# A change to a kernel

A Trainium2 kernel in raw Bass. Each change is traced through the code before it is run; then its result is given, and at the end why.

## The inputs

From the reference program:

~~~python
kernel_name = 'mk_adaln_d1_jaxref_r4_9c84b6'
~~~

The reference program's inputs, by name, type and shape:

~~~text
L0_attn_X: float32 [4, 512, 512]
L0_attn_W_in: float32 [1536, 512]
L0_attn_b_in: float32 [1536]
L0_attn_W_out: float32 [512, 512]
L0_attn_b_out: float32 [512]
L0_ffn_gate_w: float32 [64, 512]
L0_ffn_gu_w: float32 [64, 256, 512]
L0_ffn_dp_w: float32 [64, 512, 128]
L0_ffn_sh_gate_w: float32 [128, 512]
L0_ffn_sh_up_w: float32 [128, 512]
L0_ffn_sh_down_w: float32 [512, 128]
L0_ffn_sh_gate1_w: float32 [1, 512]
L0_c: float32 [4, 512]
L0_wmod: float32 [512, 3072]
~~~

## The kernel

This version passes the check below. Parts that the changes do not touch are left out, as marked.

~~~python
from contextlib import ExitStack
import numpy as np
import concourse.bass as bass
from concourse import mybir
ALU = mybir.AluOpType
ACT = mybir.ActivationFunctionType
F32 = mybir.dt.float32
BF16 = mybir.dt.bfloat16
I32 = mybir.dt.int32
U32 = mybir.dt.uint32
P = 128
BATCH = 4
SEQ = 512
D = 512
KC = D // P
TPB = SEQ // P
TOKENS = BATCH * SEQ
TILES = TOKENS // P
ROT = D // 2
HALF = ROT // 2
EXPERTS = 64
TOPK = 8
INNER = 128
EV = EXPERTS + 1
GU = 2 * INNER
WROW = KC * GU + D
WSLOTS = 4
SLOT_COLS = TOKENS // P
PAIRS = TOKENS * TOPK
XW = D + EXPERTS
EXPERT_TILES = TOKENS * TOPK // P + EXPERTS
PLAN = EXPERT_TILES + 8
ROUND = 8
AHEAD = 5
YBUFS = 4
ROUNDS = EXPERT_TILES // ROUND
assert AHEAD <= ROUND == PLAN - EXPERT_TILES
DUMMY_COL = EV * SLOT_COLS
BACK = 4
BY_PE = 6
NMOD = 6
LN_EPS = 1e-5
NEG = -3.0e38
ROOT_GUESS = 1.8348545e-20
C_ID, C_TRI, C_TRI65, C_FLAT = 0, 128, 256, 256 + EV
CONSTS = C_FLAT + PLAN
class Tally:
    def __init__(self, sem, start=0):
        self.sem, self.start, self.n = sem, start, 0
    def mark(self, ins):
        ins.then_inc(self.sem, 1)
        self.n += 1
        return self.start + self.n
def build(nc, x_in, w_in, b_col, b_row, w_out, b_out, gates, experts, c_t, w_mod, tables, rope_rows,
          rope_cols, out):
    slots = nc.dram_tensor("slot_table", [P * EXPERTS * SLOT_COLS, 1], I32)
    h2_rows = nc.dram_tensor("h2_rows", [TOKENS, XW], F32)
    y_rows = nc.dram_tensor("y_rows", [PAIRS, D], F32)
    mod_rows = nc.dram_tensor("mod_rows", [BATCH, NMOD * D], F32)
    ctx = ExitStack()
    with ctx:
        def sb(name, shape, dt=F32):
            return ctx.enter_context(nc.sbuf_tensor(name, shape, dt))
        def sem(name):
            return ctx.enter_context(nc.semaphore(name))
        x = sb("x", [P, TILES * D])
        front = sb("front", [P, KC * NMOD * D])
        region = [front[:, i * KC * D:(i + 1) * KC * D] for i in range(NMOD)]
        wmod = [region[i].rearrange("p (k d) -> p k d", k=KC) for i in (0, 3, 4, 1, 2, 5)]
        hT = region[0].rearrange("p (k s) -> p k s", k=KC)
# ... lines 71 to 80 left out
        wqkv = sb("wqkv", [P, KC * 3 * D])
# ... lines 82 to 92 left out
        rows_b = sb("rows_b", [P, 2, D])
        rows_g = sb("rows_g", [P, BATCH, D])
        gate_w = sb("gate_w", [P, KC, EV])
        const = sb("const", [P, CONSTS])
        ident = const[:, C_ID:C_ID + P]
        tri_bf = sb("tri_bf", [P, P], BF16)
        ones_bf = sb("ones_bf", [P, P], BF16)
        ones1 = sb("ones1", [P, 1])
        tbl = sb("tbl", [P, DUMMY_COL + 1], I32)
        pair = sb("pair", [P, TILES, TOPK], I32)
        first_col = sb("first_col", [P, EXPERTS], I32)
        bqc = sb("bqc", [P, KC])
        cT = sb("cT", [P, KC * BATCH])
        silu_c = sb("silu_c", [P, KC * BATCH])
        firstc = sb("firstc", [P, 2 * KC * BATCH])
        secondc = sb("secondc", [P, 2 * KC * BATCH])
        stats = sb("stats", [P, TPB, 6])
        mean_var = sb("mean_var", [P, TPB, 2])
        rstd = sb("rstd", [P, TPB])
        shift = sb("shift", [P, TPB])
# ... lines 113 to 151 left out
        rounds_f = sb("rounds_f", [1, 1])
        rounds_i = sb("rounds_i", [1, 1], I32)
        xg = [front[:, i * XW:(i + 1) * XW] for i in range(ROUND)]
        gid = sb("gid", [P, ROUND], I32)
        sid = sb("sid", [P, ROUND], I32)
        wgt = sb("wgt", [P, ROUND])
        xT = [h2T[:, i, :].rearrange("p (k t) -> p k t", k=KC) for i in range(4)]
        act, inter, iT = ([region[5][:, (2 * j + i) * P:(2 * j + i + 1) * P] for i in range(2)] for j in range(3))
        yb = [region[4][:, i * D:(i + 1) * D] for i in range(YBUFS)]
        back = [(front[:, i * TOPK * D:(i + 1) * TOPK * D] if i < 3 else wqkv[:, 0:TOPK * D])
                .rearrange("p (k d) -> p k d", k=TOPK) for i in range(BACK)]
        modr = [h2[0:BATCH, 0:3, :], h2T[0:BATCH, 0:3, :]]
        bout_r = h2[0:BATCH, 3, :]
        first = [h2T[0:BATCH, 3, :], shared_inter[0:BATCH, :]]
        mod_t = [shared_w[0:BATCH, i * D:(i + 1) * D] for i in range(3)]
        bank = [ctx.enter_context(nc.psum_tensor(f"bank{i}", [P, 512], F32)) for i in range(8)]
        mod_bank = [bank[m][0:BATCH, :] for m in (0, 1, 4, 6, 7, 0)]
        s_const = sem("s_const")
        s_small = sem("s_small")
        s_wmod = [sem(f"s_wmod{i}") for i in range(NMOD)]
        s_x0 = sem("s_x0")
        s_x1 = sem("s_x1")
        s_xrest = sem("s_xrest")
        s_win = [sem("s_win_q"), sem("s_win_kv")]
        s_att = sem("s_att")
        s_late = sem("s_late")
        s_modw = sem("s_modw")
        s_rows_a = sem("s_rows_a")
        s_rows_b = sem("s_rows_b")
        s_rows_g = sem("s_rows_g")
        s_prefill = sem("s_prefill")
        s_h2w = sem("s_h2w")
        s_scat = [sem("s_scat0"), sem("s_scat1")]
        s_tbl = [sem(f"s_tbl{i}") for i in range(4)]
        s_fill = sem("s_fill")
        s_silu = sem("s_silu")
        s_mod = sem("s_mod")
        s_modv = sem("s_modv")
        s_modT = sem("s_modT")
        s_modr = sem("s_modr")
        s_first = sem("s_first")
# ... lines 193 to 255 left out
        s_sid = sem("s_sid")
# ... lines 257 to 265 left out
        s_y = sem("s_y")
        s_sc = [sem(f"s_sc{i}") for i in range(YBUFS)]
        s_fl = [[sem(f"s_fl{i}a"), sem(f"s_fl{i}b")] for i in range(BACK)]
        s_ft = sem("s_ft")
        s_fm = sem("s_fm")
        s_fo = sem("s_fo")
        s_out = sem("s_out")
        x_view = x_in.rearrange("(b i p) d -> b p i d", i=TPB, p=P)
        out_view = out.rearrange("(g p) d -> p g d", p=P)
        x_tiles = x[:, :].rearrange("p (g d) -> p g d", g=TILES)
        h2_view = h2_rows[:, 0:D].rearrange("(b i p) d -> b p i d", i=TPB, p=P)
        w_view = h2_rows[:, D:XW].rearrange("(b i p) e -> b p i e", i=TPB, p=P)
        y_view = y_rows[:, :].rearrange("(g p k) d -> g p k d", p=P, k=TOPK)
        def x_at(g):
            return x[:, bass.ds(g * D, D)]
        def mod_row(m, b):
            return mod_rows[b, m * D:(m + 1) * D].unsqueeze(0).to_broadcast([P, D])
        def apart(eng):
            eng.nop(nofuse=True)
        LAST = BATCH - 1
        HT = TPB // 2
        def finish_h2(eng, b, tiles=range(TPB)):
            eng.wait_ge(s_rows_b, 32 * (b + 1))
            eng.wait_ge(s_tpC, KC * (b + 1))
            for i in tiles:
                eng.tensor_tensor(h2[:, i, :], h2[:, i, :], rows_b[:, 0, :], ALU.mult).then_inc(s_h2m, 1)
                eng.wait_ge(s_h2m, TPB * b + i + 1)
                eng.tensor_tensor(h2[:, i, :], h2[:, i, :], rows_b[:, 1, :], ALU.add).then_inc(s_h2, 1)
        def rounds_used(eng):
            return eng.value_load(rounds_i[0:1, 0:1], min_val=0, max_val=ROUNDS - 1) + 1
        block = ctx.enter_context(nc.Block())
        @block.sync
        def _(sp):
            sp.dma_start(cT[:, :], c_t).then_inc(s_small, 16)
            sp.dma_start(bqc[:, :], b_col).then_inc(s_small, 16)
            sp.dma_start(bout_r, b_out.to_broadcast([BATCH, D])).then_inc(s_small, 16)
            def load_wmod(m):
                sp.dma_start(wmod[m], w_mod[:, :, m * D:(m + 1) * D]).then_inc(s_wmod[m], 16)
# ... lines 304 to 308 left out
            sp.dma_start(win[:, :, D:3 * D], w_in[:, :, D:3 * D]).then_inc(s_win[1], 16)
            sp.dma_start(bias_kv[:, :, :], b_row.unsqueeze(0).to_broadcast([P, 2, D])).then_inc(s_att, 16)
            sp.dma_start(kcos[:, :, :], rope_rows[0]).then_inc(s_att, 16)
            sp.dma_start(ksin[:, :, :], rope_rows[1]).then_inc(s_att, 16)
# ... lines 313 to 317 left out
            def load_rows_a(b):
                for m in range(3):
                    sp.dma_start(rows_a[:, m, :], mod_row(m, b)).then_inc(s_rows_a, 16)
            def load_rows_b(b):
                for m in range(2):
                    sp.dma_start(rows_b[:, m, :], mod_row(3 + m, b)).then_inc(s_rows_b, 16)
            def store_rows(half):
                sp.wait_ge(s_modr, half + 1)
                sp.dma_start(mod_rows[:, :].rearrange("b (m d) -> b m d", m=NMOD)[:, 3 * half:3 * half + 3, :],
                             modr[half]).then_inc(s_modw, 16)
                sp.wait_ge(s_modw, 16 * (half + 1))
# ... lines 329 to 333 left out
            for b in range(2, BATCH):
                sp.dma_start(x_tiles[:, b * TPB:(b + 1) * TPB, :], x_view[b]).then_inc(s_xrest, 16)
            store_rows(1)
            load_rows_b(0)
            for b in range(BATCH):
                sp.dma_start(rows_g[:, b, :], mod_row(5, b)).then_inc(s_rows_g, 16)
            sp.dma_start(shared_w[:, :], experts[0]).then_inc(s_shw, 16)
            sp.wait_ge(s_fill, 3)
            sp.dma_start(slots[:, :].rearrange("(p c) w -> p (c w)", p=P), tbl[:, 0:EXPERTS * SLOT_COLS]).then_inc(s_prefill, 16)
            def next_rows_a(b):
                sp.wait_ge(s_woa, KC * b)
                sp.wait_ge(s_res, TPB * b)
                load_rows_a(b)
            for b in range(BATCH):
                if b + 1 < BATCH:
                    next_rows_a(b + 1)
                sp.wait_ge(s_h2, TPB * (b + 1))
                sp.dma_start(h2_view[b], h2[:, :, :]).then_inc(s_h2w, 16)
                sp.wait_ge(s_wt, b + 1)
# ... lines 353 to 355 left out
            def load_w(e):
                slot = (e & (WSLOTS - 1)) * WROW
                sp.dma_start(wqkv[:, bass.ds(slot, WROW)], experts[bass.ds(e, 1)].rearrange("o p w -> (o p) w")).then_inc(s_w, 16)
            for e in range(1, WSLOTS + 1):
                if e > 1:
                    sp.wait_ge(s_w, 16 * (e - 1))
                load_w(e)
            for done in s_scat:
                sp.wait_ge(done, 16 * TOPK * TILES // 2)
            for i in range(4):
                n = EXPERTS * SLOT_COLS // 4
# ... lines 367 to 369 left out
            with sp.Fori(WSLOTS + 1, EV) as e:
                done = sp.value_load(cum_i[0:1, bass.ds(e - WSLOTS, 1)], min_val=1, max_val=EXPERT_TILES)
                sp.wait_ge(s_d, done)
                apart(sp)
                sp.wait_ge(s_w, 16 * e - 16)
                apart(sp)
                load_w(e)
            sp.wait_ge(s_w, 16 * EXPERTS)
            used = rounds_used(sp)
            for landed in s_sc:
                sp.wait_ge(landed, used * (16 * ROUND // YBUFS))
            apart(sp)
            def read_back(g):
                for h in range(2):
                    ks = slice(h * TOPK // 2, (h + 1) * TOPK // 2)
                    sp.dma_start(back[g % BACK][:, ks, :], y_view[g, :, ks, :]).then_inc(s_fl[g % BACK][h], 16)
            for g in range(BACK):
                read_back(g)
            for g in range(TILES):
                sp.wait_ge(s_fo, g + 1)
                if g + BACK < TILES:
                    read_back(g + BACK)
                sp.dma_start(out_view[:, g:g + 1, :], x_tiles[:, g:g + 1, :]).then_inc(s_out, 16)
            sp.wait_ge(s_out, 16 * TILES)
        @block.gpsimd
        def _(pool):
            pool.iota(tbl[:, :], pattern=[[0, DUMMY_COL + 1]], base=PAIRS, channel_multiplier=0).then_inc(s_fill, 1)
            pool.iota(pair[:, :, :], pattern=[[P * TOPK, TILES], [1, TOPK]], base=0, channel_multiplier=TOPK).then_inc(s_fill, 1)
            pool.iota(first_col[:, :], pattern=[[SLOT_COLS, EXPERTS]], base=0, channel_multiplier=0).then_inc(s_fill, 1)
            PRES = 2 * TPB
            def residual(b, tiles=range(TPB)):
                for i in tiles:
                    t = Tally(s_pres, PRES * b + 2 * i)
                    g = x_at(b * TPB + i)
                    pool.wait_ge(s_rows_a, 48 * (b + 1))
                    pool.wait_ge(s_xn, TPB * b + i + 1)
                    if i:
                        pool.wait_ge(s_res, TPB * b + i)
                    elif b:
                        pool.wait_ge(s_res, TPB * b)
                    apart(pool)
                    a = t.mark(pool.tensor_tensor(pool_t, xn[:, i, :], rows_a[:, 1, :], ALU.mult))
                    c = t.mark(pool.tensor_tensor(g, g, rows_a[:, 2, :], ALU.add))
                    pool.wait_ge(s_pres, c)
                    apart(pool)
                    pool.tensor_tensor(g, g, pool_t, ALU.add).then_inc(s_res, 1)
            def scatter(b, first, last):
                pool.wait_ge(s_place, b + 1)
                for n in range(first, last):
                    i, k = n // TOPK, n % TOPK
                    if b == LAST and n == HT * TOPK:
                        pool.wait_ge(s_place, b + 2)
                    pool.indirect_dma_start(
                        out=slots[:, :], out_offset=bass.IndirectOffsetOnAxis(ap=place[b % 2][:, i, k:k + 1], axis=0),
                        in_=pair[:, b * TPB + i, k:k + 1], in_offset=None).then_inc(s_scat[b % 2], 16)
            residual(0)
            head = 12
            for b in range(BATCH):
                if b + 1 < BATCH:
# ... lines 429 to 436 left out
                    if b == 0:
                        pool.wait_ge(s_prefill, 16)
                        pool.wait_ge(s_fill, 3)
                    scatter(b, 0, head)
                else:
# ... lines 442 to 448 left out
                    scatter(b - 1, head + 15, TOPK * TPB)
                    scatter(b, 0, TOPK * TPB)
            pool.wait_ge(s_tbl[0], 16)
            pool.wait_ge(s_plan, 2)
# ... lines 453 to 455 left out
            def gather(t, s):
                if not (isinstance(t, int) and t < ROUND):
                    pool.wait_ge(s_T, t - ROUND + 1)
                    pool.wait_ge(s_wgt, t - ROUND + 1)
                apart(pool)
                pool.indirect_dma_start(
                    out=xg[s], out_offset=None, in_=h2_rows[:, :],
                    in_offset=bass.IndirectOffsetOnAxis(ap=gid[:, s:s + 1], axis=0),
                    bounds_check=TOKENS - 1, oob_is_err=False).then_inc(s_xg[s], 16)
            def put_rows(t, s):
                pool.wait_ge(s_sid, t + 1)
                pool.wait_ge(s_y, t + 1)
                apart(pool)
                pool.indirect_dma_start(
                    out=y_rows[:, :], out_offset=bass.IndirectOffsetOnAxis(ap=sid[:, s:s + 1], axis=0),
                    in_=yb[s % YBUFS], in_offset=None, bounds_check=PAIRS - 1,
                    oob_is_err=False).then_inc(s_sc[s % YBUFS], 16)
            for n in range(AHEAD):
                pool.wait_ge(s_gid, n + 1)
                gather(n, n)
            def round_pool(r):
                for s in range(ROUND):
                    n = s + AHEAD
                    pool.wait_ge(s_gid, r * ROUND + n + 1)
                    gather(r * ROUND + n, n % ROUND)
                    put_rows(r * ROUND + s, s)
            round_pool(0)
            used = rounds_used(pool)
            with pool.Fori(1, ROUNDS) as r:
                with pool.If(r < used):
                    round_pool(r)
            for n in range(AHEAD):
                pool.wait_ge(s_xg[n], used * 16 + 16)
        @block.scalar
        def _(sc):
            sc.wait_ge(s_small, 48)
            sc.activation(silu_c[:, :], cT[:, :], ACT.Silu).then_inc(s_silu, 1)
            def norm1(b):
                sc.wait_ge(s_mv, b + 1)
                if b:
                    sc.wait_ge(s_tpA, KC * b)
                    sc.wait_ge(s_res, TPB * b)
                for i in range(TPB):
                    sc.activation(xn[:, i, :], x_at(b * TPB + i), ACT.Identity, bias=shift[:, i:i + 1],
                                  scale=rstd[:, i:i + 1]).then_inc(s_xn, 1)
            def turned_h(b, part=range(KC)):
                sc.wait_ge(s_modv, 1)
                if b:
                    sc.wait_ge(s_q, KC * b)
                for c in part:
                    sc.wait_ge(s_tpA, KC * b + c + 1)
                    at = c * BATCH + b
                    sc.activation(hT[:, c, :], bank[c % 2][:, :], ACT.Identity, bias=firstc[:, at:at + 1],
                                  scale=firstc[:, KC * BATCH + at:KC * BATCH + at + 1]).then_inc(s_hT, 1)
            def key_norms(b, tiles=range(TPB)):
                for i in tiles:
                    sc.wait_ge(s_kro, TPB * b + i + 1)
                    if i == 0 and b:
                        sc.wait_ge(s_rn, b)
                    if i == 0 and b >= 2:
                        sc.wait_ge(s_shi, b - 1)
                    if i or b:
                        sc.wait_ge(s_ksq, TPB * b + i)
                    sc.activation(square_junk, kb, ACT.Square, accum_out=ksq[:, i:i + 1]).then_inc(s_ksq, 1)
            def take_q(b, part=range(KC)):
                if b:
                    sc.wait_ge(s_o, TPB * b)
                for c in part:
                    sc.wait_ge(s_q, KC * b + c + 1)
                    sc.activation(qT[:, c, :], bank[4 + c % 2][:, :], ACT.Identity,
                                  bias=bqc[:, c:c + 1]).then_inc(s_qT, 1)
            def norm2(b):
                if b:
                    sc.wait_ge(s_h2w, 16 * b)
                sc.wait_ge(s_mv2, b + 1)
                for i in range(TPB):
                    sc.activation(h2[:, i, :], x_at(b * TPB + i), ACT.Identity, bias=shift2[:, i:i + 1],
                                  scale=rstd2[:, i:i + 1]).then_inc(s_xn2, 1)
            def turned_h2(b, part=range(KC)):
                if b:
                    sc.wait_ge(s_shg, b)
                else:
                    sc.wait_ge(s_modw, 32)
                for c in part:
                    sc.wait_ge(s_tpC, KC * b + c + 1)
                    at = c * BATCH + b
                    sc.activation(h2T[:, c, :], bank[c % 2][:, :], ACT.Identity, scale=secondc[:, at:at + 1],
                                  bias=secondc[:, KC * BATCH + at:KC * BATCH + at + 1]).then_inc(s_h2T, 1)
            def norm2_half(b, j):
                if j == 0:
                    sc.wait_ge(s_h2w, 16 * b)
                sc.wait_ge(s_mv2, b + 1 + j)
                for i in range(HT * j, HT * j + HT):
                    sc.activation(h2[:, i, :], x_at(b * TPB + i), ACT.Identity, bias=shift2[:, i:i + 1],
                                  scale=rstd2[:, i:i + 1]).then_inc(s_xn2, 1)
            def turned_h2_half(b, j):
                sc.wait_ge(s_shg, b)
                for c in range(KC):
                    sc.wait_ge(s_tpC, KC * b + 2 * j + c // 2 + 1)
                    at = c * BATCH + b
                    sc.activation(h2T[:, c, HT * P * j:HT * P * (j + 1)],
                                  bank[c // 2][:, HT * P * (c % 2):HT * P * (c % 2 + 1)], ACT.Identity,
                                  scale=secondc[:, at:at + 1],
                                  bias=secondc[:, KC * BATCH + at:KC * BATCH + at + 1]).then_inc(s_h2T, 1)
            def exponents(b):
                if b:
                    sc.wait_ge(s_wt, b)
                sc.wait_ge(s_top, b + 1)
                for i in range(TPB):
                    sc.activation(etop[:, i, :], logit[:, i, 1:EV], ACT.Exp, bias=ntop[:, i:i + 1]).then_inc(s_ex, 1)
                if b:
                    sc.wait_ge(s_gate, b)
                sc.activation(esh[:, :], logit[:, :, 0], ACT.Exp, scale=-1.0).then_inc(s_ex, 1)
            def shared_silu(b):
                sc.wait_ge(s_shg, b + 1)
                if b:
                    sc.wait_ge(s_shi, b)
                sc.wait_ge(s_ksq, TPB * min(b + 2, BATCH))
                sc.activation(shared_act[:, :], bank[2][:, :], ACT.Silu).then_inc(s_shs, 1)
# ... lines 575 to 602 left out
            def take_x(t, s):
                sc.wait_ge(s_T, t + 1)
                if not (isinstance(t, int) and t < 4):
                    sc.wait_ge(s_G, t - 3)
                sc.activation(h2T[:, s % 4, :], bank[s % 2][:, :], ACT.Copy).then_inc(s_xT, 1)
            def silu(t, s):
                sc.wait_ge(s_G, t + 1)
                if not (isinstance(t, int) and t < 2):
                    sc.wait_ge(s_in, t - 1)
                sc.activation(act[s % 2], bank[2 + s % 2][:, 0:INNER], ACT.Silu).then_inc(s_sl, 1)
            def own_pairs(t, r, s):
                col = sc.value_load(plan[0:1, 0, bass.ds(t, 1)], min_val=0, max_val=DUMMY_COL)
                if not (isinstance(t, int) and t < ROUND):
                    sc.wait_ge(s_in, t - ROUND + 1)
                    sc.wait_ge(s_sc[s % YBUFS], 16 * (ROUND // YBUFS) * r + 16 * (s // YBUFS - 1))
                e = ((col >> (SLOT_COLS.bit_length() - 1)) + (EXPERTS - 1)) & (EXPERTS - 1)
                sc.activation(wgt[:, s:s + 1], xg[s][:, bass.ds(e + D, 1)], ACT.Copy).then_inc(s_wgt, 1)
                sc.activation(sid[:, s:s + 1], tbl[:, bass.ds(col, 1)], ACT.Copy).then_inc(s_sid, 1)
            def round_act(r):
                for s in range(ROUND):
                    take_x(r * ROUND + s + 1, s + 1)
                    own_pairs(r * ROUND + s, r, s)
                    silu(r * ROUND + s, s)
            take_x(0, 0)
            sc.wait_ge(s_plan, 2)
            for i in range(4):
                sc.wait_ge(s_tbl[i], 16)
# ... lines 630 to 635 left out
        def _(ve):
            def step(t, ins):
                ve.wait_ge(t.sem, t.mark(ins))
# ... lines 639 to 642 left out
            ve.memset(seen[:, TPB, :], 0.0).then_inc(s_cst, 1)
            def one_over_root(t, n, to, last, cols=slice(0, TPB)):
                step(t, ve.tensor_scalar(to.bitcast(I32), var[:, n, cols].bitcast(I32), 1, 0x7fffffff,
                                         ALU.logical_shift_right, ALU.bitwise_xor))
                step(t, ve.tensor_scalar(to, to, ROOT_GUESS, None, ALU.mult))
                for i in range(3):
                    step(t, ve.scalar_tensor_tensor(out=corr[:, n, cols], in0=to, scalar=-0.5, in1=to, op0=ALU.mult, op1=ALU.mult))
                    step(t, ve.tensor_tensor(corr[:, n, cols], corr[:, n, cols], var[:, n, cols], ALU.mult))
                    done = ve.scalar_tensor_tensor(out=to, in0=corr[:, n, cols], scalar=1.5, in1=to, op0=ALU.add, op1=ALU.mult)
                    if last is None or i < 2:
                        step(t, done)
                    else:
                        done.then_inc(last, 1)
# ... lines 656 to 681 left out
            def away_from_zero(m, to):
                g = mod_bank[m]
                ve.wait_ge(s_mod, m + 1)
                t0.mark(ve.tensor_scalar(mod_t[0], g, 0.0, 2.0, ALU.is_ge, ALU.mult))
                step(t0, ve.tensor_scalar(mod_t[2], g, -1.0, 0.25, ALU.mult, ALU.max))
                step(t0, ve.tensor_tensor(mod_t[1], g, mod_t[2], ALU.max))
                step(t0, ve.tensor_scalar(mod_t[2], mod_t[0], -1.0, None, ALU.add))
                step(t0, ve.tensor_tensor(to, mod_t[2], mod_t[1], ALU.mult))
# ... lines 690 to 694 left out
            VA = TPB * 6 + 11
            VQ = 4 + 1
# ... lines 697 to 718 left out
            def key_roots(b):
                t = Tally(s_va, VA * b + 6 * TPB)
                ve.wait_ge(s_ksq, TPB * (b + 1))
                step(t, ve.tensor_scalar(var[:, 2, :], ksq[:, :], 1e-24, None, ALU.max))
                if b:
                    ve.wait_ge(s_rn, b)
                    ve.wait_ge(s_ar, b)
                one_over_root(t, 2, krn[:, :], s_rn)
                assert t.n == VA - 6 * TPB, t.n
# ... lines 728 to 757 left out
            VD = 5 + TPB
            def places(b):
                t = Tally(s_vd, VD * b)
                flat = lambda a: a[:, :, :].rearrange("p i e -> p (i e)")
                ve.wait_ge(s_rk, TPB * (b + 1))
                ve.wait_ge(s_fill, 3)
                step(t, ve.tensor_copy(rank_i[:, :, :], bank[6][:, 8:8 + TPB * EV].rearrange("p (i e) -> p i e", e=EV)[:, :, 1:EV]))
                ve.nop().then_inc(s_rd, 1)
# ... lines 766 to 775 left out
                if b >= 2:
                    ve.wait_ge(s_scat[b % 2], 16 * TOPK * TPB * (b // 2))
                ve.wait_ge(s_vd, c)
                ve.tensor_scalar(place[b % 2][:, :, :], ktop[:, :, :], -1.0, None, ALU.add).then_inc(s_place, 1)
# ... lines 780 to 793 left out
            VB = 3 * TPB + 12
# ... lines 795 to 807 left out
            def roots2(b):
                t = Tally(s_vb, VB * b + 3 * TPB)
                step(t, ve.tensor_scalar(var[:, 1, :], mean_var2[:, :, 1], LN_EPS, None, ALU.add))
                one_over_root(t, 1, rstd2[:, :], None)
                ve.scalar_tensor_tensor(out=shift2[:, :], in0=mean_var2[:, :, 0], scalar=-1.0,
                                        in1=rstd2[:, :], op0=ALU.mult, op1=ALU.mult).then_inc(s_mv2, 1)
                assert t.n == VB - 3 * TPB
            def roots2_half(b, j, t):
                at = slice(HT * j, HT * j + HT)
                step(t, ve.tensor_scalar(var[:, 1, at], mean_var2[:, at, 1], LN_EPS, None, ALU.add))
                one_over_root(t, 1, rstd2[:, at], None, at)
                ve.scalar_tensor_tensor(out=shift2[:, at], in0=mean_var2[:, at, 0], scalar=-1.0,
                                        in1=rstd2[:, at], op0=ALU.mult, op1=ALU.mult).then_inc(s_mv2, 1)
# ... lines 821 to 842 left out
            def places_half(b, j, t):
                at = slice(HT * j, HT * j + HT)
                ve.wait_ge(s_rk, TPB * b + HT * (j + 1))
                if j == 0:
                    ve.wait_ge(s_scat[b % 2], 16 * TOPK * TPB * (b // 2))
                step(t, ve.tensor_copy(rank_i[:, at, :],
                                       bank[6][:, 8:8 + TPB * EV].rearrange("p (i e) -> p i e", e=EV)[:, at, 1:EV]))
# ... lines 850 to 863 left out
            VC = 3 + 3 * TPB
# ... lines 865 to 886 left out
            def shared_inner(b):
                ve.wait_ge(s_shs, b + 1)
                if b:
                    ve.wait_ge(s_shd, TPB * b)
                ve.tensor_tensor(shared_inter[:, :], bank[3][:, :], shared_act[:, :], ALU.mult).then_inc(s_shi, 1)
            def shared_sum(b, tiles=range(TPB)):
                ve.wait_ge(s_rows_g, 16 * BATCH)
                for i in tiles:
                    g = b * TPB + i
                    ve.wait_ge(s_shd, g + 1)
                    if g:
                        ve.wait_ge(s_shx, g)
                    ve.scalar_tensor_tensor(out=shared_out, in0=bank[2 + i % 2][:, :], scalar=gate_sh[:, g:g + 1],
                                            in1=rows_g[:, b, :], op0=ALU.mult, op1=ALU.mult).then_inc(s_sht, 1)
                    ve.wait_ge(s_sht, g + 1)
                    ve.tensor_tensor(x_at(g), x_at(g), shared_out, ALU.add).then_inc(s_shx, 1)
            ve.wait_ge(s_att, 16 * 3)
            keys_values(0)
# ... lines 905 to 917 left out
            for b in range(BATCH):
# ... lines 919 to 936 left out
                else:
# ... lines 938 to 962 left out
                    step(t0, ve.tensor_copy(rounds_i[:, :], rounds_f[:, :]))
                    step(t0, ve.tensor_scalar(rounds_i[:, :], rounds_i[:, :], ROUND.bit_length() - 1, None, ALU.logical_shift_right))
                    ve.tensor_scalar(past[:, :], const[0:EV, C_FLAT:C_FLAT + PLAN], cum[:, 0:1], None, ALU.is_ge).then_inc(s_past, 1)
                    finish_h2(ve, b)
# ... lines 967 to 969 left out
            t0.mark(ve.tensor_tensor(plan_f[:, 0, :], bank[7][0:1, 0:PLAN], const[0:1, C_FLAT:C_FLAT + PLAN], ALU.add))
            step(t0, ve.tensor_scalar(plan_f[:, 1, :], bank[7][0:1, 256:256 + PLAN], float(EV - 1), None, ALU.min))
            step(t0, ve.tensor_scalar(plan_f[:, 0, :], plan_f[:, 0, :], float(DUMMY_COL), None, ALU.min))
            ve.tensor_copy(plan[:, 0, :], plan_f[:, 0, :]).then_inc(s_plan, 1)
            ve.tensor_copy(plan[:, 1, :], plan_f[:, 1, :]).then_inc(s_plan, 1)
            def tokens(t, n):
                col = ve.value_load(plan[0:1, 0, bass.ds(t, 1)], min_val=0, max_val=DUMMY_COL)
                if not (isinstance(t, int) and t < ROUND):
                    ve.wait_ge(s_T, t - ROUND + 1)
                ve.tensor_scalar(gid[:, n:n + 1], tbl[:, bass.ds(col, 1)], TOPK.bit_length() - 1, None,
                                 ALU.logical_shift_right).then_inc(s_gid, 1)
            def gated(t, s):
                ve.wait_ge(s_wgt, t + 1)
                ve.wait_ge(s_sl, t + 1)
                if not (isinstance(t, int) and t < 2):
                    ve.wait_ge(s_I, t - 1)
                ve.scalar_tensor_tensor(out=inter[s % 2], in0=bank[2 + s % 2][:, INNER:GU],
                                        scalar=wgt[:, s:s + 1], in1=act[s % 2],
                                        op0=ALU.mult, op1=ALU.mult).then_inc(s_in, 1)
            def take_y(t, r, s):
                ve.wait_ge(s_d, t + 1)
                if not (isinstance(t, int) and t < YBUFS):
                    ve.wait_ge(s_sc[s % YBUFS], 16 * (ROUND // YBUFS) * r + 16 * (s // YBUFS))
                ve.tensor_copy(yb[s % YBUFS], bank[4 + s % 2][:, :]).then_inc(s_y, 1)
            def take_inter(t, s):
                ve.wait_ge(s_I, t + 1)
                if not (isinstance(t, int) and t < 2):
                    ve.wait_ge(s_d, t - 1)
                ve.tensor_copy(iT[s % 2], bank[6 + s % 2][:, 0:P]).then_inc(s_iT, 1)
            def round_ve(r):
                for s in range(ROUND):
                    t = r * ROUND + s
                    if not (isinstance(t, int) and t < 2):
                        take_y(t - 2, r if s >= 2 else r - 1, (s - 2) % ROUND)
                    if not (isinstance(t, int) and t < 1):
                        take_inter(t - 1, (s - 1) % 2)
                    tokens(t + AHEAD, (s + AHEAD) % ROUND)
                    gated(t, s)
# ... lines 1008 to 1015 left out
            with ve.Fori(1, ROUNDS) as r:
                with ve.If(r < used):
                    round_ve(r)
            take_y(used * ROUND - 2, used - 1, ROUND - 2)
            take_inter(used * ROUND - 1, ROUND - 1)
            take_y(used * ROUND - 1, used - 1, ROUND - 1)
            tf = Tally(s_fm)
            for g in range(TILES):
                part = back[g % BACK]
                ve.wait_ge(s_fl[g % BACK][1], 16 * (g // BACK + 1))
                step(tf, ve.tensor_tensor(part[:, 6, :], part[:, 6, :], part[:, 7, :], ALU.add))
                ve.wait_ge(s_ft, g + 1)
                step(tf, ve.tensor_tensor(part[:, 6, :], part[:, 6, :], bank[g % BACK][:, :], ALU.add))
                step(tf, ve.tensor_tensor(part[:, 6, :], part[:, 6, :], rows_g[:, g // TPB, :], ALU.mult))
                ve.tensor_tensor(x_at(g), x_at(g), part[:, 6, :], ALU.add).then_inc(s_fo, 1)
        @block.tensor
        def _(pe):
            pe.wait_ge(s_silu, 1)
            def modulate(m):
                pe.wait_ge(s_wmod[m], 16)
                for k in range(KC):
                    mm = pe.matmul(mod_bank[m], silu_c[:, k * BATCH:(k + 1) * BATCH], wmod[m][:, k, :],
                                   start=(k == 0), stop=(k == KC - 1))
                mm.then_inc(s_mod, 1)
# ... lines 1040 to 1047 left out
            mm.then_inc(s_modT, 1)
            def turn_h(b, part=range(KC)):
                for c in part:
                    if c < 2 and b >= 2:
# ... lines 1052 to 1061 left out
            def keys_values(b, *groups):
                pe.wait_ge(s_hT, KC * (b + 1))
                if b >= 2:
                    pe.wait_ge(s_sht, TPB * (b - 1))
                for i, j in groups or [(i, j) for i in range(TPB) for j in range(2)]:
                    if i or b:
                        pe.wait_ge(s_kvr, 2 * TPB * b + 2 * (i - 1) + j + 1)
                    for k in range(KC):
                        mm = pe.matmul(bank[2 + j][:, :], hT[:, k, i * P:(i + 1) * P],
                                       win[:, k, (j + 1) * D:(j + 2) * D], start=(k == 0), stop=(k == KC - 1))
                    mm.then_inc(s_kv, 1)
            def queries(b):
                for c in range(KC):
                    if c < 2 and b:
                        pe.wait_ge(s_or, TPB * b)
                    if c >= 2:
                        pe.wait_ge(s_qT, KC * b + c - 1)
                    for k in range(KC):
                        mm = pe.matmul(bank[4 + c % 2][:, :], win[:, k, c * P:(c + 1) * P], hT[:, k, :],
                                       start=(k == 0), stop=(k == KC - 1))
                    mm.then_inc(s_q, 1)
            def sum_keys(b):
                pe.wait_ge(s_rn, b + 1)
                pe.wait_ge(s_kvp, TPB * (b + 1))
                if b:
                    pe.wait_ge(s_top, b)
                for i in range(TPB):
                    mm = pe.matmul(bank[7][0:1, :], krn[:, i:i + 1], kv[:, i, :], start=(i == 0), stop=(i == TPB - 1))
                mm.then_inc(s_ar, 1)
            def turn_sums(b):
                pe.wait_ge(s_arow, b + 1)
                pe.wait_ge(s_cst, 2)
                if b:
                    pe.wait_ge(s_woa, KC * b)
                if b >= 2:
                    pe.wait_ge(s_rd, b - 1)
                for c in range(KC):
                    mm = pe.matmul(bank[6][:, c:c + 1], arow[:, c * P:(c + 1) * P], ones1[0:1, :], start=True, stop=True)
                mm.then_inc(s_as, 1)
            def project(b, i):
                if i == 0:
                    pe.wait_ge(s_qT, KC * (b + 1))
                    pe.wait_ge(s_qro, 2 * (b + 1))
                    pe.wait_ge(s_woa, KC * (b + 1))
                if i >= 2:
                    pe.wait_ge(s_or, TPB * b + i - 1)
                for k in range(KC):
                    mm = pe.matmul(bank[4 + i % 2][:, :], qT[:, k, i * P:(i + 1) * P], woa[:, k, :],
                                   start=(k == 0), stop=(k == KC - 1))
                mm.then_inc(s_o, 1)
            def turn_h2(b, part=range(KC)):
                pe.wait_ge(s_xn2, TPB * (b + 1))
                pe.wait_ge(s_hT, KC * min(b + 2, BATCH))
                if b:
                    pe.wait_ge(s_h2T, KC * b)
                for c in part:
                    if c >= 2:
                        pe.wait_ge(s_h2T, KC * b + c - 1)
                    for i in range(TPB):
                        mm = pe.transpose(bank[c % 2][:, i * P:(i + 1) * P], h2[:, i, c * P:(c + 1) * P], ident)
                    mm.then_inc(s_tpC, 1)
            def score(b):
                pe.wait_ge(s_h2T, KC * (b + 1))
                if b:
                    pe.wait_ge(s_top, b)
                pe.wait_ge(s_arow, b + 1)
                for i in range(TPB):
                    for k in range(KC):
                        mm = pe.matmul(bank[7][:, i * EV:(i + 1) * EV], h2T[:, k, i * P:(i + 1) * P], gate_w[:, k, :],
                                       start=(k == 0), stop=(k == KC - 1))
                    mm.then_inc(s_g, 1)
            def turn_h2_half(b, j):
                pe.wait_ge(s_xn2, TPB * b + HT * (j + 1))
                pe.wait_ge(s_hT, KC * BATCH)
                pe.wait_ge(s_h2T, KC * b + KC * j)
                for c in range(KC):
                    for i in range(HT):
                        o = HT * P * (c % 2) + i * P
                        mm = pe.transpose(bank[c // 2][:, o:o + P], h2[:, HT * j + i, c * P:(c + 1) * P], ident)
                    if c % 2:
                        mm.then_inc(s_tpC, 1)
            def score_half(b, j):
                pe.wait_ge(s_h2T, KC * b + KC * (j + 1))
                pe.wait_ge(s_top, b)
                pe.wait_ge(s_arow, b + 1)
                for i in range(HT * j, HT * j + HT):
                    for k in range(KC):
                        mm = pe.matmul(bank[7][:, i * EV:(i + 1) * EV], h2T[:, k, i * P:(i + 1) * P], gate_w[:, k, :],
                                       start=(k == 0), stop=(k == KC - 1))
                    mm.then_inc(s_g, 1)
# ... lines 1152 to 1165 left out
            def shared_down(b, tiles=range(TPB)):
                pe.wait_ge(s_shi, b + 1)
                for i in tiles:
                    if i >= 2:
                        pe.wait_ge(s_sht, TPB * b + i - 1)
                    pe.matmul(bank[2 + i % 2][:, :], shared_inter[:, i * P:(i + 1) * P], shared_w[:, KC * GU:WROW],
                              start=True, stop=True).then_inc(s_shd, 1)
            def rank(b, tiles=range(TPB)):
                pe.wait_ge(s_woa, KC * (b + 1))
                if b:
                    pe.wait_ge(s_rd, b)
                for i in tiles:
                    pe.wait_ge(s_mask, TPB * b + i + 1)
                    o = bank[6][:, 8 + i * EV:8 + (i + 1) * EV]
                    pe.matmul(o, tri_bf[:, :], mask[:, i, :], start=True, stop=False)
                    pe.matmul(o, ones_bf[:, :], seen[:, i, :], start=False, stop=True).then_inc(s_rk, 1)
            turn_h(0)
            modulate(2)
# ... lines 1184 to 1246 left out
            def turn(t, r, s):
                pe.wait_ge(s_xg[s], 16 * (r + 1))
                if not (isinstance(t, int) and t < 2):
                    pe.wait_ge(s_xT, t - 1)
                for k in range(KC):
                    mm = pe.transpose(bank[s % 2][:, k * P:(k + 1) * P], xg[s][:, k * P:(k + 1) * P], ident)
                mm.then_inc(s_T, 1)
            def gate_up(t, s, w):
                for k in range(KC):
                    mm = pe.matmul(bank[2 + s % 2][:, 0:GU], xT[s % 4][:, k, :], wqkv[:, bass.ds(w + k * GU, GU)],
                                   start=(k == 0), stop=(k == KC - 1))
                mm.then_inc(s_G, 1)
            def down(t, s, w):
                pe.wait_ge(s_iT, t + 1)
                if not (isinstance(t, int) and t < 2):
                    pe.wait_ge(s_y, t - 1)
                pe.matmul(bank[4 + s % 2][:, :], iT[s % 2], wqkv[:, bass.ds(w + KC * GU, D)],
                          start=True, stop=True).then_inc(s_d, 1)
            def turn_inter(t, s):
                pe.wait_ge(s_in, t + 1)
                if not (isinstance(t, int) and t < 2):
                    pe.wait_ge(s_iT, t - 1)
                pe.transpose(bank[6 + s % 2][:, 0:P], inter[s % 2], ident).then_inc(s_I, 1)
            kept = [pe.alloc_register(n) for n in ("pe_last_at", "pe_next_at", "pe_next_loads")]
            def expert_of(t):
                e = pe.value_load(plan[0:1, 1, bass.ds(t, 1)], min_val=1, max_val=EXPERTS)
                return (e & (WSLOTS - 1)) * WROW, e * 16
# ... lines 1274 to 1296 left out
            pe.wait_ge(s_plan, 2)
            pe.wait_ge(s_shx, TILES)
            turn(0, 0, 0)
            round_pe(0)
            used = rounds_used(pe)
            with pe.Fori(1, ROUNDS) as r:
                with pe.If(r < used):
                    round_pe(r)
            end = used * ROUND
            turn_inter(end - 1, 1)
            down(end - 1, 1, pe.snap(kept[0], min_val=0, max_val=(WSLOTS - 1) * WROW))
            for g in range(TILES):
                if g >= BACK:
                    pe.wait_ge(s_fo, g - BACK + 1)
                for k in range(BY_PE):
                    if k % (TOPK // 2) == 0:
                        pe.wait_ge(s_fl[g % BACK][k // (TOPK // 2)], 16 * (g // BACK + 1))
                    mm = pe.matmul(bank[g % BACK][:, :], ident, back[g % BACK][:, k, :], start=(k == 0), stop=(k == BY_PE - 1))
                mm.then_inc(s_ft, 1)
def _constants():
    c = np.zeros((P, CONSTS), np.float32)
    c[:, C_ID:C_ID + P] = np.eye(P)
    c[:, C_TRI:C_TRI + P] = np.triu(np.ones((P, P)), 1)
    c[:EV, C_TRI65:C_TRI65 + EV] = np.triu(np.ones((EV, EV)))
    c[:, C_FLAT:C_FLAT + PLAN] = np.arange(PLAN)
    inv = (1.0 / np.float32(10000.0) ** (np.arange(0, ROT, 2, dtype=np.float32) / np.float32(ROT))).astype(np.float32)
    freqs = np.arange(SEQ, dtype=np.float32)[:, None] * inv[None, :]
    cos = np.cos(freqs.astype(np.float64)).astype(np.float32)
    sin = np.sin(freqs.astype(np.float64)).astype(np.float32)
    by_row = lambda a: np.ascontiguousarray(a.reshape(TPB, P, ROT).transpose(1, 0, 2))
    rows = np.stack([by_row(np.concatenate([cos, cos], 1)), by_row(np.concatenate([-sin, sin], 1))])
    cols = np.ascontiguousarray(np.stack([cos.T, sin.T]))
    return c, rows, cols
def _layout(i):
    g = {n: np.asarray(a) for n, a in i.items()}
    order = np.concatenate([np.arange(0, ROT, 2), np.arange(1, ROT, 2), np.arange(ROT, D)])
# ... lines 1333 to 1351 left out
def kernel(**inputs):
    import concourse.bacc as _bacc
    from concourse.bass_utils import run_bass_kernel_spmd as _run
    nc = _bacc.Bacc("TRN2", target_bir_lowering=False, num_devices=1)
    arrays, args = {}, []
    for name, a in _layout(inputs).items():
        arrays[f"in_{name}"] = a
        args.append(nc.dram_tensor(f"in_{name}", a.shape, mybir.dt.from_np(a.dtype), kind="ExternalInput").ap())
    out = nc.dram_tensor("out_dram", (TOKENS, D), F32, kind="ExternalOutput").ap()
    build(nc, *args, out)
    r = _run(nc, [arrays], core_ids=[0])
    return r.results[0]["out_dram"].reshape(BATCH, SEQ, D)
~~~

## The check

Each version is built for the chip and then run in the instruction-level simulator with its race detector on. The run must end, and the outputs must be finite and agree with the reference within bounds. A version can fail by a data race, a semaphore race, a deadlock, NaN or inf, wrong values, a read of memory that it has not written, or a refusal by the build. The simulator fills memory that was never written with NaN and refuses most reads of bytes that still belong to an earlier tile.

## Change 1, to the kernel above

~~~diff
--- before.py
+++ after.py
@@ -26,7 +26,8 @@
 WROW = KC * GU + D
 WSLOTS = 4
 SLOT_COLS = TOKENS // P
-PAIRS = TOKENS * TOPK
+ACC = 2
+ROWS = TOKENS * ACC
 XW = D + EXPERTS
 EXPERT_TILES = TOKENS * TOPK // P + EXPERTS
 PLAN = EXPERT_TILES + 8
@@ -36,8 +37,8 @@
 ROUNDS = EXPERT_TILES // ROUND
 assert AHEAD <= ROUND == PLAN - EXPERT_TILES
 DUMMY_COL = EV * SLOT_COLS
-BACK = 4
-BY_PE = 6
+BACK = 6
+BY_PE = 2
 NMOD = 6
 LN_EPS = 1e-5
 NEG = -3.0e38
@@ -55,7 +56,7 @@
           rope_cols, out):
     slots = nc.dram_tensor("slot_table", [P * EXPERTS * SLOT_COLS, 1], I32)
     h2_rows = nc.dram_tensor("h2_rows", [TOKENS, XW], F32)
-    y_rows = nc.dram_tensor("y_rows", [PAIRS, D], F32)
+    y_rows = nc.dram_tensor("y_rows", [ROWS, D], F32)
     mod_rows = nc.dram_tensor("mod_rows", [BATCH, NMOD * D], F32)
     ctx = ExitStack()
     with ctx:
@@ -100,6 +101,7 @@
         ones1 = sb("ones1", [P, 1])
         tbl = sb("tbl", [P, DUMMY_COL + 1], I32)
         pair = sb("pair", [P, TILES, TOPK], I32)
+        zeros = sb("zeros", [P, D])
         first_col = sb("first_col", [P, EXPERTS], I32)
         bqc = sb("bqc", [P, KC])
         cT = sb("cT", [P, KC * BATCH])
@@ -158,8 +160,7 @@
         xT = [h2T[:, i, :].rearrange("p (k t) -> p k t", k=KC) for i in range(4)]
         act, inter, iT = ([region[5][:, (2 * j + i) * P:(2 * j + i + 1) * P] for i in range(2)] for j in range(3))
         yb = [region[4][:, i * D:(i + 1) * D] for i in range(YBUFS)]
-        back = [(front[:, i * TOPK * D:(i + 1) * TOPK * D] if i < 3 else wqkv[:, 0:TOPK * D])
-                .rearrange("p (k d) -> p k d", k=TOPK) for i in range(BACK)]
+        back = [front[:, i * ACC * D:(i + 1) * ACC * D].rearrange("p (k d) -> p k d", k=ACC) for i in range(BACK)]
         modr = [h2[0:BATCH, 0:3, :], h2T[0:BATCH, 0:3, :]]
         bout_r = h2[0:BATCH, 3, :]
         first = [h2T[0:BATCH, 3, :], shared_inter[0:BATCH, :]]
@@ -180,6 +181,8 @@
         s_rows_b = sem("s_rows_b")
         s_rows_g = sem("s_rows_g")
         s_prefill = sem("s_prefill")
+        s_clear = sem("s_clear")
+        s_zero = sem("s_zero")
         s_h2w = sem("s_h2w")
         s_scat = [sem("s_scat0"), sem("s_scat1")]
         s_tbl = [sem(f"s_tbl{i}") for i in range(4)]
@@ -275,7 +278,7 @@
         x_tiles = x[:, :].rearrange("p (g d) -> p g d", g=TILES)
         h2_view = h2_rows[:, 0:D].rearrange("(b i p) d -> b p i d", i=TPB, p=P)
         w_view = h2_rows[:, D:XW].rearrange("(b i p) e -> b p i e", i=TPB, p=P)
-        y_view = y_rows[:, :].rearrange("(g p k) d -> g p k d", p=P, k=TOPK)
+        y_view = y_rows[:, :].rearrange("(g p k) d -> g p k d", p=P, k=ACC)
         def x_at(g):
             return x[:, bass.ds(g * D, D)]
         def mod_row(m, b):
@@ -340,6 +343,9 @@
             sp.dma_start(shared_w[:, :], experts[0]).then_inc(s_shw, 16)
             sp.wait_ge(s_fill, 3)
             sp.dma_start(slots[:, :].rearrange("(p c) w -> p (c w)", p=P), tbl[:, 0:EXPERTS * SLOT_COLS]).then_inc(s_prefill, 16)
+            sp.wait_ge(s_clear, 1)
+            for g in range(TILES):
+                sp.dma_start(y_view[g], zeros[:, :].unsqueeze(1).to_broadcast([P, ACC, D])).then_inc(s_zero, 16)
             def next_rows_a(b):
                 sp.wait_ge(s_woa, KC * b)
                 sp.wait_ge(s_res, TPB * b)
@@ -381,7 +387,7 @@
             apart(sp)
             def read_back(g):
                 for h in range(2):
-                    ks = slice(h * TOPK // 2, (h + 1) * TOPK // 2)
+                    ks = slice(h * ACC // 2, (h + 1) * ACC // 2)
                     sp.dma_start(back[g % BACK][:, ks, :], y_view[g, :, ks, :]).then_inc(s_fl[g % BACK][h], 16)
             for g in range(BACK):
                 read_back(g)
@@ -393,9 +399,10 @@
             sp.wait_ge(s_out, 16 * TILES)
         @block.gpsimd
         def _(pool):
-            pool.iota(tbl[:, :], pattern=[[0, DUMMY_COL + 1]], base=PAIRS, channel_multiplier=0).then_inc(s_fill, 1)
-            pool.iota(pair[:, :, :], pattern=[[P * TOPK, TILES], [1, TOPK]], base=0, channel_multiplier=TOPK).then_inc(s_fill, 1)
+            pool.iota(tbl[:, :], pattern=[[0, DUMMY_COL + 1]], base=ROWS, channel_multiplier=0).then_inc(s_fill, 1)
+            pool.iota(pair[:, :, :], pattern=[[P * ACC, TILES], [0, TOPK]], base=0, channel_multiplier=ACC).then_inc(s_fill, 1)
             pool.iota(first_col[:, :], pattern=[[SLOT_COLS, EXPERTS]], base=0, channel_multiplier=0).then_inc(s_fill, 1)
+            pool.memset(zeros[:, :], 0.0).then_inc(s_clear, 1)
             PRES = 2 * TPB
             def residual(b, tiles=range(TPB)):
                 for i in tiles:
@@ -462,23 +469,28 @@
                     out=xg[s], out_offset=None, in_=h2_rows[:, :],
                     in_offset=bass.IndirectOffsetOnAxis(ap=gid[:, s:s + 1], axis=0),
                     bounds_check=TOKENS - 1, oob_is_err=False).then_inc(s_xg[s], 16)
-            def put_rows(t, s):
+            def put_rows(t, r, s):
                 pool.wait_ge(s_sid, t + 1)
                 pool.wait_ge(s_y, t + 1)
+                if s >= ACC:
+                    pool.wait_ge(s_sc[(s - ACC) % YBUFS], r * (16 * ROUND // YBUFS) + 16 * ((s - ACC) // YBUFS + 1))
+                elif not isinstance(r, int):
+                    pool.wait_ge(s_sc[(s - ACC) % YBUFS], r * (16 * ROUND // YBUFS))
                 apart(pool)
                 pool.indirect_dma_start(
                     out=y_rows[:, :], out_offset=bass.IndirectOffsetOnAxis(ap=sid[:, s:s + 1], axis=0),
-                    in_=yb[s % YBUFS], in_offset=None, bounds_check=PAIRS - 1,
-                    oob_is_err=False).then_inc(s_sc[s % YBUFS], 16)
+                    in_=yb[s % YBUFS], in_offset=None, bounds_check=ROWS - 1,
+                    oob_is_err=False, compute_op=ALU.add).then_inc(s_sc[s % YBUFS], 16)
             for n in range(AHEAD):
                 pool.wait_ge(s_gid, n + 1)
                 gather(n, n)
+            pool.wait_ge(s_zero, 16 * TILES)
             def round_pool(r):
                 for s in range(ROUND):
                     n = s + AHEAD
                     pool.wait_ge(s_gid, r * ROUND + n + 1)
                     gather(r * ROUND + n, n % ROUND)
-                    put_rows(r * ROUND + s, s)
+                    put_rows(r * ROUND + s, r, s)
             round_pool(0)
             used = rounds_used(pool)
             with pool.Fori(1, ROUNDS) as r:
@@ -617,7 +629,7 @@
                     sc.wait_ge(s_sc[s % YBUFS], 16 * (ROUND // YBUFS) * r + 16 * (s // YBUFS - 1))
                 e = ((col >> (SLOT_COLS.bit_length() - 1)) + (EXPERTS - 1)) & (EXPERTS - 1)
                 sc.activation(wgt[:, s:s + 1], xg[s][:, bass.ds(e + D, 1)], ACT.Copy).then_inc(s_wgt, 1)
-                sc.activation(sid[:, s:s + 1], tbl[:, bass.ds(col, 1)], ACT.Copy).then_inc(s_sid, 1)
+                sc.activation(sid[:, s:s + 1], tbl[:, bass.ds(col, 1)], ACT.Copy, bias=float(s % ACC)).then_inc(s_sid, 1)
             def round_act(r):
                 for s in range(ROUND):
                     take_x(r * ROUND + s + 1, s + 1)
@@ -976,7 +988,7 @@
                 col = ve.value_load(plan[0:1, 0, bass.ds(t, 1)], min_val=0, max_val=DUMMY_COL)
                 if not (isinstance(t, int) and t < ROUND):
                     ve.wait_ge(s_T, t - ROUND + 1)
-                ve.tensor_scalar(gid[:, n:n + 1], tbl[:, bass.ds(col, 1)], TOPK.bit_length() - 1, None,
+                ve.tensor_scalar(gid[:, n:n + 1], tbl[:, bass.ds(col, 1)], ACC.bit_length() - 1, None,
                                  ALU.logical_shift_right).then_inc(s_gid, 1)
             def gated(t, s):
                 ve.wait_ge(s_wgt, t + 1)
@@ -1022,12 +1034,9 @@
             tf = Tally(s_fm)
             for g in range(TILES):
                 part = back[g % BACK]
-                ve.wait_ge(s_fl[g % BACK][1], 16 * (g // BACK + 1))
-                step(tf, ve.tensor_tensor(part[:, 6, :], part[:, 6, :], part[:, 7, :], ALU.add))
                 ve.wait_ge(s_ft, g + 1)
-                step(tf, ve.tensor_tensor(part[:, 6, :], part[:, 6, :], bank[g % BACK][:, :], ALU.add))
-                step(tf, ve.tensor_tensor(part[:, 6, :], part[:, 6, :], rows_g[:, g // TPB, :], ALU.mult))
-                ve.tensor_tensor(x_at(g), x_at(g), part[:, 6, :], ALU.add).then_inc(s_fo, 1)
+                step(tf, ve.tensor_tensor(part[:, 0, :], bank[g % BACK][:, :], rows_g[:, g // TPB, :], ALU.mult))
+                ve.tensor_tensor(x_at(g), x_at(g), part[:, 0, :], ALU.add).then_inc(s_fo, 1)
         @block.tensor
         def _(pe):
             pe.wait_ge(s_silu, 1)
@@ -1309,8 +1318,8 @@
                 if g >= BACK:
                     pe.wait_ge(s_fo, g - BACK + 1)
                 for k in range(BY_PE):
-                    if k % (TOPK // 2) == 0:
-                        pe.wait_ge(s_fl[g % BACK][k // (TOPK // 2)], 16 * (g // BACK + 1))
+                    if k % (ACC // 2) == 0:
+                        pe.wait_ge(s_fl[g % BACK][k // (ACC // 2)], 16 * (g // BACK + 1))
                     mm = pe.matmul(bank[g % BACK][:, :], ident, back[g % BACK][:, k, :], start=(k == 0), stop=(k == BY_PE - 1))
                 mm.then_inc(s_ft, 1)
 def _constants():
~~~

### Trace

1. Hunks in order.
- Constants: `PAIRS` goes; `ACC = 2`, `ROWS = TOKENS * ACC` = 4096. `BACK` 4→6, `BY_PE` 6→2.
- `y_rows` becomes [4096, 512]; `zeros` [128, 512] is new in SBUF (2 KiB a partition).
- `back` becomes six views of `front`, each [128, 2, 512]; `wqkv` is no longer used for it.
- Semaphores `s_clear` and `s_zero` are new; `s_fl` grows to six pairs. `y_view` has k=2.
- Sync: 16 DMAs of zeros into `y_view[g]`; `read_back` takes one k per half.
- Pool: `tbl` fill 4096; `pair` with a zero step over k; a memset; `put_rows(t, r, s)` with new waits and `compute_op=ALU.add`; a wait on `s_zero`.
- Scalar: `sid` with `bias=float(s % ACC)`. Vector: `gid` shift 1; shorter tail, one wait removed. PE tail: banks `g % 6`, two matmuls.

2. Index values. `pair[p,g,k]` = 256g + 2p = 2·(128g + p), i.e. twice the token, for every k. `gid` shifts by `ACC.bit_length() - 1` = 1, giving the token. An unfilled slot holds 4096, so `gid` = 2048 > `TOKENS - 1` and is skipped. `sid` = 2·token + s%2, at most 4095; unfilled gives 4096 or 4097, above `bounds_check=ROWS - 1`. All of these are exact in the engine's fp32. The dummy column 1040 is inside the iota over `DUMMY_COL + 1`. As `ROUND` is 8, s parity is tile parity in every round.

3. Is `bias=float(...)` legal on `ACT.Copy`, and applied? The Trainium skill says ACTIVATE computes func(scale·in + bias), with scale and bias as immediates, and that adding a constant runs on this engine; it notes that id 128 gets Copy operand handling in the back end without giving the detail. By the formula the result is correct. If the bias were dropped, neighbouring tiles would share rows; that stays a residual risk rather than a finding.

4. Duplicates inside one accumulate. The Trainium skill's DMA page warns that a repeated index in one scatter keeps one addend, and that an accumulate must wait for an earlier DMA on the same bytes. One tile holds slots of one expert; with top-8 selection a token holds one slot per expert, so in-bounds rows are unique within a tile. The code that fills places is partly left out, and its output is unchanged by the diff.

5. Two tiles on one row. Tiles t and t+1 differ in parity, so their rows differ. Tile t and t-2 share parity. Waits for round r, 32 increments per semaphore per round:
- s=2: `s_sc[0]` ≥ 32r + 16, tile 0 landed. s=3: `s_sc[1]` likewise.
- s=4: `s_sc[2]` ≥ 32r + 16. s=6: `s_sc[0]` ≥ 32r + 32, which is tile 4. s=7: `s_sc[1]` ≥ 32r + 32, tile 5.
- s=0, r register: `s_sc[(0-2)%4]` = `s_sc[2]` ≥ 32r, tile 6 of the previous round. s=1: `s_sc[3]`, tile 7.
- Round 0, s<2: r is a Python int and no predecessor exists.
Each predecessor waited on its own, so the chain covers t-4, t-6 and the rest of the parity. All are issued on Pool after the wait, with `apart(pool)` between.

6. Could a partial count meet one of these waits? `s_sc[0]` carries tiles 0 and 4 of each round. Tile 4 is issued after tile 2 landed, and tile 2 after tile 0 landed. At most one DMA per semaphore is in flight, so each threshold is reached by one DMA's full 16.

7. Zeroing. `pool.memset(zeros...)` increments `s_clear`; Sync waits for 1, then issues 16 DMAs, each +16 on `s_zero`. Pool waits for `16 * TILES` = 256 before `round_pool(0)`, hence before the first accumulate. 256 is the total, so overlapping DMAs on one semaphore cannot satisfy it early. The views cover rows 256g to 256g+255, all 4096. A source may repeat with step 0. Accumulate is issued from GpSimd, which the skill requires, and no cast is involved.

8. Deadlock? Memset stands fourth on Pool with no wait before it, so Sync's `s_clear` wait ends early. The zero DMAs add no other wait. In the rounds, put_rows(t) waits for t-2, already issued on the same queue; the `s_y` and `s_sid` waits of tile t do not depend on a scatter later than t. `take_y` for tile 4 needs `s_sc[0]` ≥ 16, tile 0. No cycle forms in the printed lines. `round_pe` is partly left out and unchanged.

9. `back` against `front`. Six views of 1024 columns end at 6144 of 12288. `xg` occupies 0..4607, `yb` is region 4 (8192..10239), `act/inter/iT` region 5. The overlap is with `xg` only. Sync starts `read_back` after every `s_sc` reaches `used * 32`. The last real tile's scatter needs `s_y`, which needs its `down` on PE, issued after `turn` of tile `end`; PE matmuls complete in program order. `own_pairs` reads `xg` before `s_sid`, which put_rows waits for. The prefetched gathers past the end have every index 2048 and move no row; Pool issues them before the last `put_rows`, whose `s_sc` Sync waits for.

10. Banks 4 and 5, newly used by the tail. `down` writes `bank[4 + s % 2]` and `take_y` reads it before `s_y`. Chain: `s_y` → put_rows → `s_sc` → Sync → `s_fl[4][0]` → PE's matmul into bank 4. Banks 0 to 3: `take_x(end)` precedes `own_pairs(end-1)` on ScalarE, and `silu` and `gated` precede `s_d` and `s_y`. Every earlier reader is therefore finished.

11. Tail, by hand. g=0: k=0 waits `s_fl[0][0]` ≥ 16, k=1 waits `s_fl[0][1]` ≥ 16; start at k=0, stop at k=1. Vector's removed wait on `s_fl[..][1]` is replaced through PE: `s_ft` ≥ g+1 follows both loads. Vector then overwrites `part[:, 0, :]` after PE has read it, and `step` waits before the addition. g=6: PE waits `s_fo` ≥ 1, so bank 0 was read; Sync issued `read_back(6)` after `s_fo` ≥ 1, and the threshold becomes 32. g=15: `back[3]`, bank 3, `s_fo` ≥ 10, `s_fl[3]` ≥ 48; loads g=3, 9, 15 give 48. The multiply has one PSUM input.

12. Read of `y_rows` against accumulates: `s_sc` totals close that for all four semaphores. Values: even and odd rows together hold all eight weighted contributions, and the two identity matmuls sum them. `gated` applies the weight before `down`, unchanged.

13. Space: 2 KiB added; the total cannot be formed because declarations are left out. Six more semaphores are added (two, plus four in `s_fl`); hidden lines prevent a total. Any hidden use of `PAIRS` cannot be checked.

14. Forecast. No fault follows from the printed lines. The riskiest access is the accumulate into `y_rows` by tiles sharing a token; it is closed by `pool.wait_ge(s_sc[(s - ACC) % YBUFS], ...)` together with the parity bias on `sid`. Remaining doubt lies in the Copy bias, in how an accumulating scatter is tracked by the race detector, and in SBUF space. A pass is expected.

Verdict before the run: it passes the check (chance of passing: 78 in 100).

### Result

The version passed the check.

## Why change 1 passed

A near version failed with a data race:

~~~text
RaceCondition: Single-core race (core 0)
WRITE(front) without proper synchronization with prior op WRITE(front) that updates s_fl0b to 16, but this WRITE only waited on s_fl0b >= 0. Both are SDMA packets (numbered per (queue, engine) ring, over the whole run, in the order their producers registered them): prior is packets on HWDGE queue of SP (qSPDynamicHW) engines 0,1,2,3,4,5,6,7,8,9,10,11,12,13,14,15 (#144 on engine 0); current is packets on HWDGE queue of SP (qSPDynamicHW) engines 0,1,2,3,4,5,6,7,8,9,10,11,12,13,14,15 (#156 on engine 0): same ring (engine 0), but no packet from #144 up to (not including) #156 carries DMB or WB, an [cut]
[cut]
~~~

From that version to this one:

~~~diff
--- before.py
+++ after.py
@@ -27,5 +27,5 @@
 WSLOTS = 4
 SLOT_COLS = TOKENS // P
-ACC = 4
+ACC = 2
 ROWS = TOKENS * ACC
 XW = D + EXPERTS
~~~

The easiest place to break is the reuse of `back[g % BACK]`. Each `read_back` writes two halves of `front`, on `s_fl[..][0]` and `s_fl[..][1]`. Before `read_back(6)` rewrites `back[0]`, both first loads must have been waited for.

The change removes VectorE's `ve.wait_ge(s_fl[g % BACK][1], ...)`. That leaves only PE's `if k % (ACC // 2) == 0` wait, inside `for k in range(BY_PE)`. With `ACC = 2` and `BY_PE` 2, k=0 waits for the first half and k=1 for the second. Then `s_ft`, `s_fo` and Sync's `s_fo` wait carry both to `read_back(6)`.

The near version differs only in `ACC = 4`. There `ACC // 2` is 2, so of k=0 and k=1 only k=0 waits, and nothing waits for `s_fl0b`. The message says exactly that: a prior WRITE(front) updates `s_fl0b` to 16, and the later one waited on `s_fl0b >= 0`. The pair is likely the second halves of g=0 and g=6. Rows 2 and 3 would also go unsummed (not run).

The deciding rule is in the message and in the Trainium skill's DMA page: two DMAs on one ring that write the same bytes are not ordered, so a completion wait is needed. The earlier kernel had that VectorE wait, and PE's wait at k=4.

The trace in hindsight. The forecast was right. Step 11 decided it: k=1 waits for `s_fl[0][1]`, so the removed VectorE wait is replaced through PE and `s_ft`. Recounted, 16, 32 and 48 on `s_fl`, 32 per round on `s_sc`, and 256 on `s_zero` all hold. "The overlap is with `xg` only" in step 9 holds only among the three uses it names: `hT` and some `wmod` views also lie in those columns of `front`, and their printed uses come before the expert rounds. 

Step 4 rests on the left-out place lines, and the claim in step 9 that the prefetched gathers move no row rests on plan contents whose producing lines are partly left out. The pass shows that the build accepts the Copy bias of step 3, that the race detector reports nothing on the accumulating scatters, and that the SBUF space suffices. The values by themselves do not show that the bias is applied: with the bias dropped, the even rows alone could hold the same sums, and only a report on the shared rows would tell; none came. The pass settles nothing about the chip.

To carry over. When a buffer is loaded by two DMAs on separate semaphores and a consumer's wait is removed, run the remaining loop with its actual constants and check that every semaphore is still waited for before the buffer is loaded again.
